# A change to a kernel

A Trainium2 kernel in Tile. Each change is traced through the code before it is run; then its result is given, and at the end why.

## The inputs

From the reference program:

~~~python
kernel_name = 'mk_flamingo_gated_d2_seqx_r8_573f72'
~~~

The reference program's inputs, by name, type and shape:

~~~text
x: float32 [8, 128, 512]
ctx_4096: float32 [8, 128, 512]
mask_BxSxS2_bk0: bool [8, 128, 128]
g_xattn: float32 [2]
g_ffn: float32 [2]
L0_xattn_position_bias: float32 [32, 128, 128]
L0_xattn_ln_weight: float32 [512]
L0_xattn_w_q: float32 [4096, 512]
L0_xattn_w_k: float32 [4096, 512]
L0_xattn_w_v: float32 [4096, 512]
L0_xattn_w_out: float32 [512, 4096]
L0_ffn_qweight: int32 [64, 512]
L0_ffn_qzeros: int32 [4, 64]
L0_ffn_scales: float32 [4, 512]
L0_ffn_bias: float32 [512]
L1_xattn_Wq_w: float32 [512, 512]
L1_xattn_Wq_b: float32 [512]
L1_xattn_Wk_w: float32 [512, 512]
L1_xattn_Wk_b: float32 [512]
L1_xattn_fn_w: float32 [512]
L1_xattn_qn_w: float32 [512]
L1_xattn_kn_w: float32 [512]
L1_ffn_base_W: float32 [512, 512]
L1_ffn_base_b: float32 [512]
L1_ffn_router_W: float32 [15, 512]
L1_ffn_router_b: float32 [15]
L1_ffn_A: float32 [8, 16, 512]
L1_ffn_B: float32 [8, 512, 16]
L1_ffn_expert_map: int32 [15]
~~~

## The kernel

This version passes the check below.

~~~python
from contextlib import ExitStack
import concourse.bass as bass
import concourse.tile as tile
from concourse import mybir
from concourse.masks import make_identity
from concourse._compat import with_exitstack
F32 = mybir.dt.float32
F32R = mybir.dt.float32r
I32 = mybir.dt.int32
U8 = mybir.dt.uint8
AF = mybir.ActivationFunctionType
ALU = mybir.AluOpType
AX = mybir.AxisListType
P = 128
NB = 8
D = 512
NDC = D // P
H = 32
NP = H // 2
NU = 2 * H
HALF = NB // 2
NR = 15
NE = 8
RANK = 16
MASKED = 1e30
BANKS = {"mm": 3, "sc": 2, "tp": 1, "av": 2}
RAWS = 4
VS = 10
ATS = 5
TAGS = {"s": 3, "raw": RAWS, "at": ATS, "wo": 8, "v": VS, "pr": 4, "sel": 4, "k": 1, "q": 1, "pT": 2}
def pipeline(chains):
    chains, running = list(chains), []
    while chains or running:
        if chains:
            running.append(chains.pop(0))
        left = []
        for c in running:
            try:
                next(c)
                left.append(c)
            except StopIteration:
                pass
        running = left
@with_exitstack
def kernel_body(
    ctx: ExitStack,
    tc: tile.TileContext,
    x: bass.AP,
    cx: bass.AP,
    ctxT: bass.AP,
    mask: bass.AP,
    g_xattn: bass.AP,
    g_ffn: bass.AP,
    pbias: bass.AP,
    ln_w: bass.AP,
    wq: bass.AP,
    wk: bass.AP,
    wv: bass.AP,
    wo: bass.AP,
    qweight: bass.AP,
    qzeros: bass.AP,
    scales: bass.AP,
    f0_bias: bass.AP,
    wq1: bass.AP,
    bq1: bass.AP,
    wk1: bass.AP,
    bk1: bass.AP,
    fn_w: bass.AP,
    fn_wp: bass.AP,
    qn_wp: bass.AP,
    kn_wp: bass.AP,
    base_w: bass.AP,
    base_b: bass.AP,
    router_w: bass.AP,
    router_b: bass.AP,
    lora_a: bass.AP,
    lora_b: bass.AP,
    expert_map: bass.AP,
    out: bass.AP,
):
    nc = tc.nc
    sb = ctx.enter_context(tc.tile_pool(name="sb", bufs=1))
    small = ctx.enter_context(tc.tile_pool(name="small", bufs=3))
    psum = ctx.enter_context(tc.tile_pool(name="psum", bufs=1, space=bass.MemoryType.PSUM))
    def keep(shape, name, dtype=F32):
        return sb.tile(shape, dtype, tag=name, name=name)
    def slot(shape, tag, name, bufs, dtype=F32):
        return sb.tile(shape, dtype, tag=tag, name=name, bufs=bufs)
    def ptile(shape, tag, name):
        return psum.tile(shape, F32, tag=tag, name=name, bufs=BANKS[tag])
    def wide(t):
        return t.bitcast(F32)
    def split(high, low, src, low_engine=None):
        nc.scalar.copy(high, src)
        (low_engine or nc.vector).tensor_tensor(low, src, wide(high), ALU.subtract)
    def product(out, terms, start=True, stop=True):
        n = len(terms)
        for i, ((lh, ll), (rh, rl)) in enumerate(terms):
            first, last = start and i == 0, stop and i == n - 1
            nc.tensor.matmul(out, lhsT=lh, rhs=rh, start=first, stop=False)
            nc.tensor.matmul(out, lhsT=lh, rhs=rl, start=False, stop=False)
            nc.tensor.matmul(out, lhsT=ll, rhs=rh, start=False, stop=last)
    raws = {}
    def load(key, src):
        t = slot([P, D], "raw", f"raw_{key}", RAWS)
        nc.sync.dma_start(out=t, in_=src)
        raws[key] = t
    def split_weight(key, tag, bufs, low_engine=None):
        t = raws.pop(key)
        high = slot([P, D], tag, f"{key}_h", bufs, F32R)
        low = slot([P, D], tag, f"{key}_l", bufs, F32R)
        split(high, low, t, low_engine or nc.gpsimd)
        return high, low
    wkqs, wvs, wos, biases = {}, {}, {}, {}
    def plan(u):
        p, r = divmod(u, 4)
        if r % 2 == 0:
            h = u // 2 + 1
            return [("wk", h, wk[:, h]), ("wq", h, wq[:, h])] if h < H else []
        if r == 1:
            if p + 1 == NP:
                return []
            return [(f"wv{j}", p + 1, wv[:, p + 1, 2 * j : 2 * j + 2]) for j in range(2)]
        return [("wo", 2 * p + j, wo[:, 2 * p + j]) for j in range(2)]
    def load_unit(u):
        if u < NU:
            for kind, i, src in plan(u):
                load(f"{kind}_{i}", src)
    def split_unit(u):
        for kind, i, _ in plan(u):
            key = f"{kind}_{i}"
            if kind in ("wk", "wq"):
                wkqs[kind, i] = split_weight(key, "wkq", 8)
            elif kind == "wo":
                wos[i] = split_weight(key, "wo", 8)
            else:
                wvs[i, int(kind[2])] = split_weight(key, "wv", 8)
    def load_bias(g):
        if g < H // 4:
            t = slot([P, 4, P], "bias", f"bias_{g}", 2)
            nc.sync.dma_start(out=t, in_=pbias[:, g * 4 : (g + 1) * 4])
            biases[g] = t
    cxT = [slot([P, 2, NDC, HALF * P], "cx", f"cxT{i}", 2, F32R) for i in range(2)]
    xqT = [slot([P, 2, NDC, HALF * P], "xq", f"xqT{i}", 2, F32R) for i in range(2)]
    cx_raw = {}
    def load_ctx(half):
        for dc in range(NDC):
            t = slot([P, HALF * P], "v", f"cxraw{half}{dc}", VS)
            nc.sync.dma_start(out=t, in_=ctxT[:, dc, half * HALF * P : (half + 1) * HALF * P])
            cx_raw[half, dc] = t
    def split_ctx(half):
        for dc in range(NDC):
            split(
                cxT[half][:, 0, dc, :], cxT[half][:, 1, dc, :], cx_raw.pop((half, dc)),
                nc.vector if dc % 2 == 0 else nc.gpsimd,
            )
    load("wk_0", wk[:, 0])
    load_ctx(0)
    for j in range(2):
        load(f"wv{j}_0", wv[:, 0, 2 * j : 2 * j + 2])
    xs = [keep([P, D], f"x{b}") for b in range(NB)]
    for b in range(HALF):
        nc.sync.dma_start(out=xs[b], in_=x[b])
    load("wq_0", wq[:, 0])
    gates_in = keep([P, 4], "gates_in")
    nc.sync.dma_start(out=gates_in[:, 0:2], in_=g_xattn.partition_broadcast(P))
    nc.sync.dma_start(out=gates_in[:, 2:4], in_=g_ffn.partition_broadcast(P))
    lnw = keep([P, NDC], "lnw")
    nc.sync.dma_start(out=lnw, in_=ln_w)
    load_ctx(1)
    for b in range(HALF, NB):
        nc.sync.dma_start(out=xs[b], in_=x[b])
    mask_u8 = keep([P, NB, P], "mask_u8", U8)
    nc.sync.dma_start(out=mask_u8, in_=mask.rearrange("b q k -> q b k"))
    load_bias(0)
    ident = keep([P, P], "ident")
    make_identity(nc, ident)
    neghalf = keep([P, NB], "neghalf")
    nc.gpsimd.memset(neghalf, -0.5)
    tg = keep([P, 4], "tg")
    nc.scalar.activation(tg, gates_in, AF.Tanh)
    tgx0, tgx1, tgf0, tgf1 = (tg[:, i : i + 1] for i in range(4))
    def inverse_root(dst, ss, eps):
        nc.gpsimd.tensor_scalar(ss, ss, 1.0 / D, eps, ALU.mult, ALU.add)
        rsqrt(dst, ss)
    def rsqrt(dst, src):
        nc.gpsimd.tensor_tensor(dst, src, neghalf[:, : src.shape[1]], ALU.pow)
    def over_free(w, n=P):
        return w.unsqueeze(2).to_broadcast([P, NDC, n])
    wkqs["wk", 0] = split_weight("wk_0", "wkq", 8)
    split_ctx(0)
    for j in range(2):
        wvs[0, j] = split_weight(f"wv{j}_0", "wv", 8)
    def prep(half):
        bs = range(half * HALF, (half + 1) * HALF)
        mv = small.tile([P, HALF, 2], F32, tag="mv", name=f"mv_{half}")
        for j, b in enumerate(bs):
            st = small.tile([P, 6], F32, tag="st", name=f"st_{b}")
            nc.vector.bn_stats(st, xs[b])
            nc.vector.bn_aggr(mv[:, j, :], st)
        var = mv[:, :, 1]
        ve, r1, ms, r2 = (
            small.tile([P, HALF], F32, tag=n, name=f"{n}_{half}") for n in ("ve", "r1", "ms", "r2")
        )
        nc.vector.tensor_scalar_add(ve, var, 1e-5)
        rsqrt(r1, ve)
        nc.vector.tensor_tensor(ms, var, r1, ALU.mult)
        nc.vector.tensor_tensor(ms, ms, r1, ALU.mult)
        nc.vector.tensor_scalar_add(ms, ms, 1e-5)
        rsqrt(r2, ms)
        for j, b in enumerate(bs):
            h0 = slot([P, D], "s", f"h0_{b}", 3)
            nc.vector.tensor_scalar(
                h0, xs[b], mv[:, j, 0:1], r1[:, j : j + 1], ALU.subtract, ALU.mult
            )
            xq_b = slot([P, D], "t", f"xq_{b}", 1)
            nc.scalar.activation(xq_b, h0, AF.Copy, scale=r2[:, j : j + 1])
            nc.vector.scalar_tensor_tensor(xs[b], h0, tgx0, xs[b], ALU.mult, ALU.add)
            tp = ptile([P, NDC, P], "tp", f"tpx_{b}")
            for dc in range(NDC):
                nc.tensor.transpose(tp[:, dc, :], xq_b[:, bass.ts(dc, P)], ident)
            xw = slot([P, NDC, P], "at", f"xw_{b}", ATS)
            nc.vector.tensor_tensor(xw, tp, over_free(lnw), ALU.mult)
            cols = bass.ts(j, P)
            split(xqT[half][:, 0, :, cols], xqT[half][:, 1, :, cols], xw, nc.gpsimd)
    mneg = keep([P, NB, P], "mneg")
    anykey = keep([P, NB], "anykey")
    def prep_mask():
        nc.vector.tensor_scalar(mneg, mask_u8, -1.0, MASKED, ALU.add, ALU.mult)
        nc.vector.tensor_reduce(anykey, mask_u8, AX.X, ALU.max)
    vs, attns, probs, scored = {}, {}, {}, {}
    def project_v(p, b):
        half, j = divmod(b, HALF)
        ps = ptile([P, 2, 2 * P], "mm", f"psv_{p}_{b}")
        for n in range(2):
            cols = bass.ts(j + n, P)
            product(
                ps[:, n, :],
                [
                    (
                        tuple(cxT[half][:, i, dc, cols] for i in range(2)),
                        tuple(w[:, bass.ts(dc % 2, 2 * P)] for w in wvs[p, dc // 2]),
                    )
                    for dc in range(NDC)
                ],
            )
        vh = slot([P, 2, 2 * P], "v", f"vh_{p}_{b}", VS, F32R)
        vl = slot([P, 2, 2 * P], "v", f"vl_{p}_{b}", VS, F32R)
        split(vh, vl, ps)
        for i in range(2):
            vs[p, b + i] = vh[:, i, :], vl[:, i, :]
    def project(u, what, between=None):
        h, half = divmod(u, 2)
        wh, wl = wkqs[f"w{what}", h]
        src = (xqT if what == "q" else cxT)[half]
        ps = ptile([P, HALF * P], "mm", f"ps{what}_{u}")
        terms = [
            ((wh[:, bass.ts(dc, P)], wl[:, bass.ts(dc, P)]), (src[:, 0, dc, :], src[:, 1, dc, :]))
            for dc in range(NDC)
        ]
        product(ps, terms[:2], stop=False)
        if between is not None:
            between()
        product(ps, terms[2:], start=False)
        t = slot([P, HALF, 2, P], what, f"{what}_{u}", 1, F32R)
        split(t[:, :, 0, :], t[:, :, 1, :], ps.rearrange("p (b t) -> p b t", b=HALF))
        return t
    def add_masks(u):
        h, half = divmod(u, 2)
        s = slot([P, HALF, P], "s", f"s_{u}", 3)
        nc.gpsimd.tensor_tensor(
            s,
            mneg[:, half * HALF : (half + 1) * HALF, :],
            biases[h // 4][:, h % 4, :].unsqueeze(1).to_broadcast([P, HALF, P]),
            ALU.add,
        )
        return s
    def both(out, lhs, rhs):
        for i in range(2):
            nc.tensor.matmul(out, lhsT=lhs[i], rhs=rhs, start=(i == 0), stop=(i == 1))
    def scores(u, q, k, s):
        half = u % 2
        bs = slice(half * HALF, (half + 1) * HALF)
        for i in range(2):
            ps = ptile([P, 2, 2, P], "sc", f"sc_{u}_{i}")
            for j in range(2):
                b = 2 * i + j
                both(ps[:, j], (q[:, b, 0, :], q[:, b, 1, :]), k[:, b].rearrange("p i t -> p (i t)"))
            for part in range(2):
                two = s[:, 2 * i : 2 * i + 2, :]
                nc.vector.tensor_tensor(two, ps[:, :, part, :], two, ALU.add)
        nm = small.tile([P, HALF], F32, tag="nm", name=f"nm_{u}")
        nc.vector.tensor_reduce(nm, s, AX.X, ALU.max, negate=True)
        sm = small.tile([P, HALF], F32, tag="sm", name=f"sm_{u}")
        for j in range(HALF):
            nc.scalar.activation(
                s[:, j, :], s[:, j, :], AF.Exp, bias=nm[:, j : j + 1], accum_out=sm[:, j : j + 1]
            )
        rs = small.tile([P, HALF], F32, tag="rs", name=f"rs_{u}")
        nc.vector.reciprocal(rs, sm)
        nc.vector.tensor_tensor(rs, rs, anykey[:, bs], ALU.mult)
        nc.vector.tensor_tensor(s, s, rs.unsqueeze(2).to_broadcast([P, HALF, P]), ALU.mult)
        probs[u] = s
    def transpose_probs(u):
        s = probs.pop(u)
        tp = ptile([P, HALF, P], "tp", f"tpp_{u}")
        for j in range(HALF):
            nc.tensor.transpose(tp[:, j, :], s[:, j, :], ident)
        t = slot([P, HALF, 2, P], "pT", f"pT_{u}", 2, F32R)
        split(t[:, :, 0, :], t[:, :, 1, :], tp)
        probs[u] = t
    def attend(u):
        h, half = divmod(u, 2)
        pT = probs.pop(u)
        cols = bass.ts(h % 2, P)
        a = slot([P, 2, HALF, P], "at", f"a_{u}", ATS, F32R)
        ah, al = a[:, 0], a[:, 1]
        t = slot([P, HALF, P], "t", f"t_{u}", 1)
        for i in range(2):
            two = slice(2 * i, 2 * i + 2)
            av = ptile([P, 2, 2, P], "av", f"av_{u}_{i}")
            for j in range(2):
                b = 2 * i + j
                vh, vl = vs[h // 2, half * HALF + b]
                both(av[:, j], (vh[:, cols], vl[:, cols]), pT[:, b].rearrange("p i t -> p (i t)"))
            nc.scalar.copy(ah[:, two], av[:, :, 0, :])
            nc.vector.tensor_tensor(t[:, two], av[:, :, 0, :], wide(ah[:, two]), ALU.subtract)
            nc.vector.tensor_tensor(al[:, two], av[:, :, 1, :], t[:, two], ALU.add)
        attns[h, half] = ah, al
    cols_all = keep([P, NB, 60], "cols")
    places = {}
    def col(name, b, n=1):
        if name not in places:
            places[name] = sum(m for _, m in places.values()), n
        at, n = places[name]
        assert at + n <= 60
        return cols_all[:, b, at : at + n]
    def add_to_x(b, ps, factor, then=None):
        out = {} if then is None else {"accum_out": col(f"sum{then}", b)}
        nc.vector.scalar_tensor_tensor(xs[b], ps, factor, xs[b], ALU.mult, ALU.add, **out)
    def project_out(p, b):
        half, j = divmod(b, HALF)
        ps = ptile([P, D], "mm", f"pso_{p}_{b}")
        product(
            ps,
            [
                (tuple(a[:, j, :] for a in attns[h, half]), wos[h])
                for h in (2 * p, 2 * p + 1)
            ],
        )
        add_to_x(b, ps, tgx0, "h1" if p == NP - 1 else None)
    def load_cx(b):
        t = slot([P, D], "cxb", f"cxb_{b}", 2)
        nc.sync.dma_start(out=t, in_=cx[b])
        return t
    def context_norms(b):
        t = load_cx(b)
        r = rcs[:, b : b + 1]
        nc.scalar.activation(t, t, AF.Square, accum_out=r)
        nc.vector.tensor_scalar(r, r, 1.0 / D, 1e-6, ALU.mult, ALU.add)
        rsqrt(r, r)
    def unpack_weights():
        qw = slot([P, D], "bias", "qw", 2, I32)
        sc = slot([P, D], "cxb", "scl", 2)
        qz = keep([P, 64], "qz", I32)
        for half in range(2):
            nc.sync.dma_start(out=qw[bass.ts(half, 64), :], in_=qweight)
            for g in range(4):
                rows = bass.ds(half * 64 + g * 16, 16)
                nc.sync.dma_start(out=qz[rows, :], in_=qzeros[g].partition_broadcast(16))
                nc.sync.dma_start(out=sc[rows, :], in_=scales[g].partition_broadcast(16))
        zi = slot([P, 64, 8], "raw", "zi", RAWS, I32)
        for j in range(8):
            nc.vector.tensor_scalar(
                zi[:, :, j], qz, 4 * j, 15, ALU.logical_shift_right, ALU.bitwise_and
            )
        zf = slot([P, D], "cxb", "zf", 2)
        nc.vector.tensor_scalar_add(zf, zi.rearrange("p c j -> p (c j)"), 1.0)
        parts = []
        for jj in range(NDC):
            wi = slot([P, D], "raw", f"wi_{jj}", RAWS, I32)
            for half in range(2):
                rows = bass.ts(half, 64)
                nc.vector.tensor_scalar(
                    wi[rows, :],
                    qw[rows, :],
                    4 * (4 * half + jj),
                    15,
                    ALU.logical_shift_right,
                    ALU.bitwise_and,
                )
            w = slot([P, D], "raw", f"wf_{jj}", RAWS)
            nc.vector.tensor_tensor(w, wi, zf, ALU.subtract)
            nc.gpsimd.tensor_tensor(w, w, sc, ALU.mult)
            high = slot([P, D], "wv", f"wfh{jj}", 8, F32R)
            low = slot([P, D], "wv", f"wfl{jj}", 8, F32R)
            split(high, low, w)
            parts.append((high, low))
        return parts
    rcs = keep([P, NB], "rcs")
    fnw_p, knw, qnw = (keep([P, NDC], n) for n in ("fnw_p", "knw", "qnw"))
    for t, src in ((fnw_p, fn_wp), (knw, kn_wp), (qnw, qn_wp)):
        nc.sync.dma_start(out=t, in_=src)
    load_unit(0)
    for u in range(NU + 1):
        p, r = divmod(u, 4)
        load_unit(u + 1)
        if u < NU:
            if u % 8 == 3:
                load_bias(u // 8 + 1)
            split_unit(u)
            k = project(u, "k")
        if p > 0:
            project_out(p - 1, 2 * r)
        if u == 0:
            project_v(0, 0)
            project_v(0, 2)
            prep(0)
            wkqs["wq", 0] = split_weight("wq_0", "wkq", 8)
            split_ctx(1)
        elif u == 1:
            project_v(0, 4)
            prep(1)
        elif u == 2:
            project_v(0, 6)
        elif r == 3 and p + 1 < NP:
            project_v(p + 1, 0)
        elif r < 3 and p < NP:
            project_v(p, 2 + 2 * r)
        turn = (lambda: transpose_probs(u - 1)) if u > 0 else None
        if u < NU:
            q = project(u, "q", turn)
        else:
            turn()
        if p > 0:
            project_out(p - 1, 2 * r + 1)
        if u == 0:
            prep_mask()
        if 8 <= u < 8 + NB:
            context_norms(u - 8)
        if u == NU - 5:
            w_ffn = unpack_weights()
        if u < NU:
            s = add_masks(u)
        if u > 0:
            attend(u - 1)
        if u < NU:
            scores(u, q, k, s)
    for b in range(2, NB):
        project_out(NP - 1, b)
    def load_row(name, src):
        t = slot([P, D], "v", name, VS)
        nc.sync.dma_start(out=t, in_=src.partition_broadcast(P))
        return t
    def load_small(shape, name, src, dtype=F32):
        t = keep(shape, name, dtype)
        nc.sync.dma_start(out=t, in_=src)
        return t
    bk = load_row("bk", bk1)
    bias0 = load_row("bias0", f0_bias)
    bq = load_row("bq", bq1)
    bb = load_row("bb", base_b)
    fnw = load_row("fnw", fn_w)
    def load_matrix(name, src, tag, scale=None, beside=None, low_engine=None):
        parts = []
        for dc in range(NDC):
            load(f"{name}{dc}", src[:, dc, :])
            t = raws.pop(f"{name}{dc}")
            n = D if beside is None else D + beside.shape[2]
            high = slot([P, n], tag, f"{name}h{dc}", 8, F32R)
            low = slot([P, n], tag, f"{name}l{dc}", 8, F32R)
            if scale is None:
                split(high[:, :D], low[:, :D], t, low_engine or nc.gpsimd)
            else:
                c = scale[:, dc : dc + 1]
                nc.scalar.activation(high, t, AF.Copy, scale=c)
                nc.vector.scalar_tensor_tensor(low, t, c, wide(high), ALU.mult, ALU.subtract)
            if beside is not None:
                split(high[:, D:], low[:, D:], beside[:, dc, :])
            parts.append((high, low))
        return parts
    wk1_p = load_matrix("wk1", wk1, "wkq", fnw_p)
    qkn = keep([P, NDC], "qkn")
    nc.vector.tensor_tensor(qkn, qnw, knw, ALU.mult)
    nc.vector.tensor_scalar(bias0, bias0, tgf0, None, ALU.mult)
    nc.vector.tensor_scalar(bb, bb, tgf1, None, ALU.mult)
    def transposed(b, name, src):
        tp = ptile([P, NDC, P], "av", f"tp{name}_{b}")
        for dc in range(NDC):
            nc.tensor.transpose(tp[:, dc, :], src[:, bass.ts(dc, P)], ident)
        return tp
    def work(b, name, tag, shape=(P, D), dtype=F32):
        return slot(list(shape), tag, f"{name}_{b}", TAGS[tag], dtype)
    def parts_of(b, name, src):
        t = work(b, name, "at", (P, NDC, 2, P), F32R)
        split(t[:, :, 0, :], t[:, :, 1, :], src)
        return t
    def layernorm(b, name, gate=None):
        negm = col(f"nm{name}", b)
        nc.scalar.mul(negm, col(f"sum{name}", b), -1.0 / D)
        t = work(b, name, "s")
        src, dst = xs[b], t
        if name == "h1":
            dst = t.rearrange("p (jj a r) -> p r a jj", jj=NDC, a=2)
            src = src.rearrange("p (r a jj) -> p r a jj", a=2, jj=NDC)
        nc.scalar.activation(dst, src, AF.Identity, bias=negm)
        ss = col(f"ss{name}", b)
        nc.scalar.activation(work(b, f"junk{name}", "k"), xs[b], AF.Square, bias=negm, accum_out=ss)
        yield
        r = col(f"r{name}", b)
        inverse_root(r, ss, 1e-5)
        rg = r
        if gate is not None:
            rg = col(f"rg{name}", b)
            nc.gpsimd.tensor_tensor(rg, r, gate, ALU.mult)
        tp = transposed(b, name, t)
        hT = parts_of(b, f"{name}T", tp)
        yield
        return hT, r, rg
    def add_row(b, row):
        for n in range(2):
            cols = bass.ts(n, D // 2)
            nc.gpsimd.tensor_tensor(xs[b][:, cols], xs[b][:, cols], row[:, cols], ALU.add)
    def dense(b, name, hT, ws):
        ps = ptile([P, D], "mm", f"ps{name}_{b}")
        product(ps, [((hT[:, dc, 0, :], hT[:, dc, 1, :]), ws[dc]) for dc in range(NDC)])
        return ps
    def inverse_rms(b, name, src):
        junk = work(b, f"junk{name}", "q")
        ss = col(f"ss{name}", b)
        nc.scalar.activation(junk, src, AF.Square, accum_out=ss)
        r = col(f"ir{name}", b)
        inverse_root(r, ss, 1e-6)
        return r
    kTs = [slot([P, NDC, HALF, 2, P], "xq", f"kT{i}", 2, F32R) for i in range(2)]
    fns = {}
    def keys(b):
        half, j = divmod(b, HALF)
        ps = ptile([P, D], "mm", f"psk_{b}")
        cols = bass.ts(j, P)
        product(
            ps,
            [
                (tuple(cxT[half][:, i, dc, cols] for i in range(2)), wk1_p[dc])
                for dc in range(NDC)
            ],
        )
        k = work(b, "k", "s")
        nc.vector.scalar_tensor_tensor(k, ps, rcs[:, b : b + 1], bk, ALU.mult, ALU.add)
        yield
        r2 = inverse_rms(b, "k", k)
        yield
        nc.scalar.activation(k, k, AF.Copy, scale=r2)
        yield
        tp = transposed(b, "k", k)
        kw = work(b, "kw", "pT", (P, NDC, P))
        nc.vector.tensor_tensor(kw, tp, over_free(qkn), ALU.mult)
        split(kTs[half][:, :, j, 0, :], kTs[half][:, :, j, 1, :], kw)
        yield
    def values(b):
        half, j = divmod(b, HALF)
        if j == 0:
            fns[half] = slot([P, 2, HALF, D], "cx", f"fn{half}", 2, F32R)
        t = load_cx(b)
        nc.vector.scalar_tensor_tensor(t, t, rcs[:, b : b + 1], fnw, ALU.mult, ALU.mult)
        split(fns[half][:, 0, j, :], fns[half][:, 1, j, :], t)
    def ffn0(b):
        hT, _, rg = yield from layernorm(b, "h1", tgf0)
        add_row(b, bias0)
        ps = dense(b, "f0", hT, w_ffn)
        add_to_x(b, ps, rg, "h2")
        yield
    def xattn1(b):
        half, j = divmod(b, HALF)
        hT, rh, _ = yield from layernorm(b, "h2")
        ps = dense(b, "q", hT, wq1_p)
        q = work(b, "q", "wo")
        nc.vector.scalar_tensor_tensor(q, ps, rh, bq, ALU.mult, ALU.add)
        r = inverse_rms(b, "q", q)
        nc.gpsimd.tensor_scalar_mul(r, r, float(D) ** -0.5)
        yield
        tp = transposed(b, "q", q)
        qT = parts_of(b, "qT", tp)
        yield
        sc = ptile([P, 2, P], "sc", f"s1_{b}")
        for n in range(2 * NDC):
            fc, i = divmod(n, 2)
            nc.tensor.matmul(
                sc.rearrange("p i t -> p (i t)"),
                lhsT=qT[:, fc, i, :],
                rhs=kTs[half][:, fc, j].rearrange("p i t -> p (i t)"),
                start=(n == 0),
                stop=(n == 2 * NDC - 1),
            )
        p = work(b, "p1", "wo", (P, P))
        nc.scalar.copy(p, sc[:, 0, :])
        nc.vector.tensor_tensor(p, sc[:, 1, :], p, ALU.add)
        nm = col("nm1", b)
        nc.vector.tensor_reduce(nm, p, AX.X, ALU.max, negate=True)
        nc.vector.tensor_tensor(nm, nm, r, ALU.mult)
        yield
        sm = col("sm1", b)
        nc.scalar.activation(p, p, AF.Exp, bias=nm, scale=r, accum_out=sm)
        rs = col("rs1", b)
        nc.vector.reciprocal(rs, sm)
        nc.vector.tensor_tensor(rs, rs, tgx1, ALU.mult)
        yield
        tp = ptile([P, P], "tp", f"tpp1_{b}")
        nc.tensor.transpose(tp, p, ident)
        pT = work(b, "pT1", "v", (P, 2, P), F32R)
        split(pT[:, 0, :], pT[:, 1, :], tp)
        yield
        av = ptile([P, D], "mm", f"av1_{b}")
        product(av, [((pT[:, 0, :], pT[:, 1, :]), (fns[half][:, 0, j, :], fns[half][:, 1, j, :]))])
        add_to_x(b, av, rs, "h3")
        yield
    NS = (D + NR + 1) // 2
    def ffn1(b):
        hT, rh, rg = yield from layernorm(b, "h3", tgf1)
        add_row(b, bb)
        pss = [ptile([P, NS], "mm", f"o{i}_{b}") for i in range(2)]
        for i in (1, 0):
            product(
                pss[i],
                [
                    (
                        (hT[:, dc, 0, :], hT[:, dc, 1, :]),
                        tuple(w[:, i * NS : (i + 1) * NS] for w in bw[dc]),
                    )
                    for dc in range(NDC)
                ],
            )
        pr = work(b, "pr", "pr", (P, 2, NR))
        p, left = pr[:, 0, :], pr[:, 1, :]
        nc.vector.scalar_tensor_tensor(
            p, pss[1][:, D - NS : D - NS + NR], rh, rb, ALU.mult, ALU.add
        )
        nm = col("nmr", b)
        nc.vector.tensor_reduce(nm, p, AX.X, ALU.max, negate=True)
        sm = col("smr", b)
        nc.scalar.activation(p, p, AF.Exp, bias=nm, accum_out=sm)
        o = work(b, "out", "raw")
        for i, n in ((1, D - NS), (0, NS)):
            cols = slice(i * NS, i * NS + n)
            nc.vector.scalar_tensor_tensor(
                o[:, cols], pss[i][:, :n], rg, xs[b][:, cols], ALU.mult, ALU.add
            )
        rs = col("rsr", b)
        nc.vector.reciprocal(rs, sm)
        nc.vector.tensor_tensor(rs, rs, rh, ALU.mult)
        nc.vector.tensor_scalar(p, p, rs, None, ALU.mult)
        top = col("top", b, 8)
        nc.vector.max(top, p)
        nc.vector.match_replace(left, top, p, -1.0)
        sel = work(b, "sel", "sel", (P, NR))
        nc.vector.scalar_tensor_tensor(sel, left, 0.0, p, ALU.is_lt, ALU.mult)
        hp = ptile([P, 2, P], "sc", f"la_{b}")
        for n in range(2 * NDC):
            dc, i = divmod(n, 2)
            nc.tensor.matmul(
                hp.rearrange("p i t -> p (i t)"),
                lhsT=la[:, i, dc, :],
                rhs=hT[:, dc].rearrange("p i t -> p (i t)"),
                start=(n == 0),
                stop=(n == 2 * NDC - 1),
            )
        hw = work(b, "hw", "wo", (P, P))
        nc.scalar.copy(hw, hp[:, 0, :])
        nc.vector.tensor_tensor(hw, hp[:, 1, :], hw, ALU.add)
        yield
        tp = ptile([P, P], "tp", f"tps_{b}")
        nc.tensor.transpose(tp[:NR], sel, ident)
        selT = work(b, "selT", "wo", (P, P))[:NR]
        nc.scalar.copy(selT, tp[:NR])
        yield
        we = ptile([P, P], "tp", f"we_{b}")
        nc.tensor.matmul(we, lhsT=onehot, rhs=selT, start=True, stop=True)
        nc.vector.scalar_tensor_tensor(hw, we, 2.0, hw, ALU.mult, ALU.mult)
        hws = work(b, "hws", "v", (P, 2, P), F32R)
        split(hws[:, 0, :], hws[:, 1, :], hw)
        yield
        ps = ptile([P, D], "mm", f"lb_{b}")
        product(ps, [((hws[:, 0, :], hws[:, 1, :]), (lb[:, 0, :], lb[:, 1, :]))])
        nc.vector.scalar_tensor_tensor(o, ps, tgf1, o, ALU.mult, ALU.add)
        nc.sync.dma_start(out=out[b], in_=o)
        yield
    pipeline(keys(b) for b in range(NB))
    pipeline(ffn0(b) for b in range(NB))
    wq1_p = load_matrix("wq1", wq1, "wkq", low_engine=nc.vector)
    for b in range(NB):
        values(b)
    rw_f = keep([P, NDC, NR + 1], "rw_f")
    nc.gpsimd.memset(rw_f, 0.0)
    nc.sync.dma_start(out=rw_f[:, :, :NR], in_=router_w)
    bw = load_matrix("bw", base_w, "wv", beside=rw_f)
    la_raw = slot([P, NDC, P], "wo", "la_raw", 8)
    nc.sync.dma_start(out=la_raw, in_=lora_a)
    la = slot([P, 2, NDC, P], "at", "la", ATS, F32R)
    split(la[:, 0], la[:, 1], la_raw, nc.gpsimd)
    lb_raw = slot([P, D], "wo", "lb_raw", 8)
    nc.sync.dma_start(out=lb_raw, in_=lora_b)
    lb = slot([P, 2, D], "at", "lb", ATS, F32R)
    split(lb[:, 0, :], lb[:, 1, :], lb_raw, nc.gpsimd)
    rb = keep([P, NR], "rb")
    nc.sync.dma_start(out=rb, in_=router_b.partition_broadcast(P))
    em_i = load_small([NR, 1], "em_i", expert_map.unsqueeze(1), I32)
    em_f = keep([NR, 1], "em_f")
    nc.vector.tensor_copy(em_f, em_i)
    e_i = work(0, "e_i", "wo", (P, NE, RANK), I32)[:NR]
    nc.gpsimd.iota(e_i, pattern=[[1, NE], [0, RANK]], base=0, channel_multiplier=0)
    onehot = keep([NR, NE * RANK], "onehot")
    nc.vector.tensor_copy(onehot, e_i.rearrange("n e r -> n (e r)"))
    nc.vector.tensor_scalar(onehot, onehot, em_f, None, ALU.is_equal)
    pipeline(xattn1(b) for b in range(NB))
    pipeline(ffn1(b) for b in range(NB))
def kernel(**inputs):
    import numpy as _np
    import concourse.bacc as _bacc
    import concourse.tile as _tile
    from concourse import mybir as _mybir
    from concourse.bass_utils import run_bass_kernel_spmd as _run
    a = {k: _np.asarray(v) for k, v in inputs.items()}
    def rows(w):
        return w.T.reshape(NDC, P, -1).transpose(1, 0, 2)
    def heads(w, n):
        return w.reshape(n, -1, NDC, P).transpose(3, 0, 2, 1)
    def column(v):
        return v.reshape(NDC, P).T
    cx = a["ctx_4096"]
    laid = {
        "x": a["x"],
        "cx": cx,
        "cxT": rows(cx.reshape(NB * P, D)),
        "mask": a["mask_BxSxS2_bk0"],
        "g_xattn": a["g_xattn"],
        "g_ffn": a["g_ffn"],
        "pbias": a["L0_xattn_position_bias"].transpose(1, 0, 2),
        "ln_w": column(a["L0_xattn_ln_weight"]),
        "wq": heads(a["L0_xattn_w_q"], H),
        "wk": heads(a["L0_xattn_w_k"], H),
        "wv": heads(a["L0_xattn_w_v"], NP),
        "wo": a["L0_xattn_w_out"].reshape(D, H, P).transpose(2, 1, 0),
        "qweight": a["L0_ffn_qweight"],
        "qzeros": a["L0_ffn_qzeros"],
        "scales": a["L0_ffn_scales"],
        "f0_bias": a["L0_ffn_bias"],
        "wq1": rows(a["L1_xattn_Wq_w"]),
        "bq1": a["L1_xattn_Wq_b"],
        "wk1": rows(a["L1_xattn_Wk_w"]),
        "bk1": a["L1_xattn_Wk_b"],
        "fn_w": a["L1_xattn_fn_w"],
        "fn_wp": column(a["L1_xattn_fn_w"]),
        "qn_wp": column(a["L1_xattn_qn_w"]),
        "kn_wp": column(a["L1_xattn_kn_w"]),
        "base_w": rows(a["L1_ffn_base_W"]),
        "base_b": a["L1_ffn_base_b"],
        "router_w": rows(a["L1_ffn_router_W"]),
        "router_b": a["L1_ffn_router_b"],
        "lora_a": rows(a["L1_ffn_A"].reshape(NE * RANK, D)),
        "lora_b": a["L1_ffn_B"].transpose(0, 2, 1).reshape(NE * RANK, D),
        "expert_map": a["L1_ffn_expert_map"],
    }
    nc = _bacc.Bacc("TRN2", target_bir_lowering=False, num_devices=1, dynamic_dma_scratch_size=1024)
    arrays, args = {}, []
    for name, v in laid.items():
        v = _np.ascontiguousarray(v)
        arrays[f"in_{name}_dram"] = v
        args.append(
            nc.dram_tensor(
                f"in_{name}_dram", v.shape, _mybir.dt.from_np(v.dtype), kind="ExternalInput"
            ).ap()
        )
    args.append(nc.dram_tensor("out_0_dram", (NB, P, D), F32, kind="ExternalOutput").ap())
    with _tile.TileContext(nc) as tc:
        kernel_body(tc, *args)
    r = _run(nc, [arrays], core_ids=[0])
    return r.results[0]["out_0_dram"]
~~~

## The check

Each version is built for the chip and then run in the instruction-level simulator with its race detector on. The run must end, and the outputs must be finite and agree with the reference within bounds. A version can fail by a data race, a semaphore race, a deadlock, NaN or inf, wrong values, a read of memory that it has not written, or a refusal by the build. The simulator fills memory that was never written with NaN and refuses most reads of bytes that still belong to an earlier tile. Tile gives a tile its slot at its first write; tiles of one tag take their slots in the order in which the code first writes them, while other ready work may be reordered; a deadlock over slots is found when the kernel is built.

## Change 1, to the kernel above

~~~diff
--- before.py
+++ after.py
@@ -401,53 +401,6 @@
     fnw_p, knw, qnw = (keep([P, NDC], n) for n in ("fnw_p", "knw", "qnw"))
     for t, src in ((fnw_p, fn_wp), (knw, kn_wp), (qnw, qn_wp)):
         nc.sync.dma_start(out=t, in_=src)
-    load_unit(0)
-    for u in range(NU + 1):
-        p, r = divmod(u, 4)
-        load_unit(u + 1)
-        if u < NU:
-            if u % 8 == 3:
-                load_bias(u // 8 + 1)
-            split_unit(u)
-            k = project(u, "k")
-        if p > 0:
-            project_out(p - 1, 2 * r)
-        if u == 0:
-            project_v(0, 0)
-            project_v(0, 2)
-            prep(0)
-            wkqs["wq", 0] = split_weight("wq_0", "wkq", 8)
-            split_ctx(1)
-        elif u == 1:
-            project_v(0, 4)
-            prep(1)
-        elif u == 2:
-            project_v(0, 6)
-        elif r == 3 and p + 1 < NP:
-            project_v(p + 1, 0)
-        elif r < 3 and p < NP:
-            project_v(p, 2 + 2 * r)
-        turn = (lambda: transpose_probs(u - 1)) if u > 0 else None
-        if u < NU:
-            q = project(u, "q", turn)
-        else:
-            turn()
-        if p > 0:
-            project_out(p - 1, 2 * r + 1)
-        if u == 0:
-            prep_mask()
-        if 8 <= u < 8 + NB:
-            context_norms(u - 8)
-        if u == NU - 5:
-            w_ffn = unpack_weights()
-        if u < NU:
-            s = add_masks(u)
-        if u > 0:
-            attend(u - 1)
-        if u < NU:
-            scores(u, q, k, s)
-    for b in range(2, NB):
-        project_out(NP - 1, b)
     def load_row(name, src):
         t = slot([P, D], "v", name, VS)
         nc.sync.dma_start(out=t, in_=src.partition_broadcast(P))
@@ -479,7 +432,6 @@
                 split(high[:, D:], low[:, D:], beside[:, dc, :])
             parts.append((high, low))
         return parts
-    wk1_p = load_matrix("wk1", wk1, "wkq", fnw_p)
     qkn = keep([P, NDC], "qkn")
     nc.vector.tensor_tensor(qkn, qnw, knw, ALU.mult)
     nc.vector.tensor_scalar(bias0, bias0, tgf0, None, ALU.mult)
@@ -684,7 +636,54 @@
         nc.vector.scalar_tensor_tensor(o, ps, tgf1, o, ALU.mult, ALU.add)
         nc.sync.dma_start(out=out[b], in_=o)
         yield
-    pipeline(keys(b) for b in range(NB))
+    load_unit(0)
+    for u in range(NU):
+        p, r = divmod(u, 4)
+        load_unit(u + 1)
+        if u % 8 == 3:
+            load_bias(u // 8 + 1)
+        split_unit(u)
+        k = project(u, "k")
+        if p > 0:
+            project_out(p - 1, 2 * r)
+        if u == 0:
+            project_v(0, 0)
+            project_v(0, 2)
+            prep(0)
+            wkqs["wq", 0] = split_weight("wq_0", "wkq", 8)
+            split_ctx(1)
+        elif u == 1:
+            project_v(0, 4)
+            prep(1)
+        elif u == 2:
+            project_v(0, 6)
+        elif r == 3 and p + 1 < NP:
+            project_v(p + 1, 0)
+        elif r < 3:
+            project_v(p, 2 + 2 * r)
+        q = project(u, "q", (lambda: transpose_probs(u - 1)) if u > 0 else None)
+        if p > 0:
+            project_out(p - 1, 2 * r + 1)
+        if u == 0:
+            prep_mask()
+        if 8 <= u < 8 + NB:
+            context_norms(u - 8)
+        if u == NU - 5:
+            w_ffn = unpack_weights()
+        s = add_masks(u)
+        if u > 0:
+            attend(u - 1)
+        scores(u, q, k, s)
+    ks = [keys(b) for b in range(NB)]
+    for b in range(HALF):
+        project_out(NP - 1, b)
+    transpose_probs(NU - 1)
+    wk1_p = load_matrix("wk1", wk1, "wkq", fnw_p)
+    next(ks[0])
+    attend(NU - 1)
+    for b in range(HALF, NB):
+        project_out(NP - 1, b)
+    pipeline(ks)
     pipeline(ffn0(b) for b in range(NB))
     wq1_p = load_matrix("wq1", wq1, "wkq", low_engine=nc.vector)
     for b in range(NB):
~~~

### Trace

1. Hunks in diff order.
 - Hunk 1 removes the main loop over `u` and the trailing `project_out(NP - 1, b)` from their place before `load_row`. Tags that the moved loop uses include "v", "wkq", "wv", "wo", "raw", "bias", "s", "at", "pT", "t", and PSUM tags "mm", "sc", "tp", "av".
 - Hunk 2 removes `wk1_p = load_matrix(...)` from before `qkn`. Tags "raw" and "wkq".
 - Hunk 3 puts the loop after the definition of `ffn1`, as `range(NU)` instead of `range(NU + 1)`. It unrolls the last trip by hand, creates `ks` as a list of generators, advances `ks[0]` once before `attend(NU - 1)`, then calls `pipeline(ks)`.
 - Unmoved, and so now ahead of the loop: the five `load_row` calls, the `qkn`, `bias0` and `bb` arithmetic, and the `tile()` calls of `kTs`.

2. Names after the move. `keys` reads `wk1_p` as a closure variable. `ks = [keys(b) ...]` only creates generators, whose bodies start at `next`. `wk1_p` is assigned before `next(ks[0])`. `w_ffn` is assigned at u = 59, before `ffn0` runs. `rcs`, `qnw`, `knw`, `tgf0` and `tgf1` are all bound and written before the moved arithmetic. No unbound name.

3. The unrolled last trip. With NU = 64, u = 63 has p = 15, r = 3, and calls `project_out(14, 6)` and `project_out(14, 7)`. `attend(62)` also runs in that trip, so `attns[30, 0]` and `attns[31, 0]` exist. `project_out(15, b)` for b = 0..3 reads exactly half 0 of heads 30 and 31. For b = 4..7 it needs `attns[31, 1]`, which `attend(63)` writes just before. Each b is added once, and `"h1"` sums are still taken at p = NP - 1. The lambda over `u` is called inside `project` in the same trip, so it sees the right `u`. Indices close.

4. Does the early advance of `ks[0]` break the generator? The first `next` runs the product into an "mm" tile and writes `k` in tag "s", then stops at the first `yield`. `pipeline(ks)` resumes it from there. It finishes one step earlier than before, and `pipeline` handles `StopIteration`. `cxT` and `rcs[:, 0:1]` are complete (`context_norms(0)` at u = 8). Closed.

5. `kTs` in tag "xq", two slots. The `tile()` calls now precede the loop, which first writes `xqT`. A slot is given at the first write, so `xqT[0]` and `xqT[1]` take the slots in `prep`, and `kT0` takes one at the split in `keys`, after every q projection is in the code. Closed by the first-write rule.

6. Tag "v", `VS = 10` slots. First writes in the new code order:
 - `cxraw00..03`, `cxraw10..13`: 8 tiles.
 - `bk`, `bias0`, `bq`, `bb`, `fnw`: 5 tiles, each written by the DMA in `load_row`.
 - `vh_0_0`, `vl_0_0`, `vh_0_2`, `vl_0_2`, `vh_0_4`, `vl_0_4`, and so on.
 
 In the code before the change, the five rows came after the last `vh`/`vl`. Now they come first. The question is how long they hold their slots.

7. Last readers of the five rows. `bk` is read in `keys(b)` up to b = 7. `bias0` is read by `add_row` in `ffn0`. `fnw` is read in `values`. `bq` is read in `xattn1`, and `bb` in `ffn1`. Every one of these stands after the loop. They also depend on it: `keys` needs `wk1_p` in "wkq" slots, which come after all the `wk`/`wq` weights in that tag. `ffn0`, `xattn1` and `ffn1` work on `xs[b]`, which holds every `project_out`. `fnw` is read by `values`, whose split writes `fn` tiles in tag "cx", after `cxT` is released by the last use in `keys`. So none can be released before the loop is finished.

8. Slots left for the loop: 10 - 5 = 5, once the `cxraw` tiles are gone. `split_ctx(0)` frees four, which lets `bq`, `bb` and `fnw` in; at that point 4 `cxraw1` + 5 rows leave 1 free slot. `vh_0_0` takes it. `vl_0_0` waits for a `cxraw1` tile to go. `split_ctx(1)` does not depend on V, so if the scheduler may run it ahead, four more slots come free. Then `vl_0_0`, `vh_0_2`, `vl_0_2` and `vh_0_4` take them. All 5 are in use.

9. Now `vl_0_4` (u = 1, `project_v(0, 4)`) needs a sixth. What frees one? `vs[0, 0]` and `vs[0, 1]` are read through `vs[h // 2, half * HALF + b]` with h // 2 = 0 and half = 0, that is in `attend(0)` (head 0) and `attend(2)` (head 1). The same two calls read `vh_0_2` and `vl_0_2`. `vh_0_4` is read by `attend(1)` and `attend(3)`. So the earliest release of any of the five comes after `attend(2)`.

10. Could `attend(2)` be scheduled ahead of `vl_0_4`? `attend(2)` first writes `a_2` (tag "at"), `t_2` (tag "t", 1 slot) and `av_2_0` (tag "av"). Tiles of one tag are first written in code order, so `a_1`, `t_1` and `av_1_i` come before them. `t_2` in the single "t" slot also needs `t_1` finished. `attend(1)` has u = 1, half = 1, and reads `vs[0, 4..7]`, both high and low: `both(av[:, j], (vh[:, cols], vl[:, cols]), ...)`. It needs `vl_0_4`, and also `vh_0_6`, `vl_0_6` behind it in the tag.
 
 The cycle: `vl_0_4` waits for a slot released by matmuls of `attend(2)`; these write `av_2_0`, which comes in its tag after `av_1_1` of `attend(1)`; `av_1_1` needs `vh_0_6`, which comes behind `vl_0_4` in "v". Reordering of other work cannot open it, since the order within "av" and "v" is fixed.

11. Check of the need against the constant. One pair p needs 4 calls of `project_v` with 2 tiles each, so 8 live tiles; `VS = 10` gives one call of slack. Five is below 8, which agrees with step 10. If `split_ctx(1)` could not pass `vl_0_0`, the jam would come sooner, with the same result.

12. Remaining places. Row contents are not overwritten early, since their slots are held. "raw" in the loop is unaffected by the move, and `wk1` loads follow the last `wo` pieces. "wkq" has 8 slots for the 8 `wk1` parts, freed as the last projections end. In "s", `k_0` follows `s_63`, and its slot comes from earlier `s` tiles. No new tag or larger tile is introduced, so no space sum is called for. No new operand kind appears on any engine.

13. Weighing. Steps 2 to 5 close. Steps 6 to 11 give a slot cycle in tag "v" that holds on every schedule, and it is met when the kernel is built, before any value is computed. The argument rests on the first-write and in-tag order rules. The forecast is a deadlock.

Verdict before the run: it deadlocks (chance of passing: 3 in 100).

### Result

The version deadlocked.

~~~text
DeadlockException: Deadlock detected!
Tile bias_2_1870 (needed by I-1871, InstDMACopy from kernel.py::141) is waiting for a slot of tag 'bias' of pool 'sb' (bufs=2); all of that tag's slots are held by bias_0_115, bias_1_733.
Tile vl_0_4_452 (needed by I-454, InstTensorTensor from kernel.py::95) is waiting for a slot of tag 'v' of pool 'sb' (bufs=10); all of that tag's slots are held by bb_162, bias0_158, bk_156, bq_160, fnw_164, vh_0_0_229, vh_0_2_258, vh_0_4_451, vl_0_0_230, vl_0_2_259.
Tile wq_3_h_865 (needed by I-867, InstTensorCopy from kernel.py::94) is waiting for a slot of tag 'wkq' of pool 'sb' (bufs=8); all of that tag's slots are held by wk_2_h_607, wk_2_l_608, wk_3_h_861, wk_3_l_862, wq_1_h_184, wq_1_l_185, wq_2_h_611, wq_2_l_612.
Tile s_6_1238 (needed by I-1239, InstTensorTensor from kernel.py::271) is waiting for a slot of tag 's' of pool 'sb' (bufs=3); all of that tag's slots are held by s_3_812, s_4_954, s_5_1096.
Tile psq_3_788 (needed by I-789, InstMatmult from kernel.py::100) is waiting for a slot of tag 'mm' of pool 'psum' (bufs=3); all of that tag's slots are held by psv_0_4_426, psv_0_6_631, psv_1_0_759.
Tile raw_wq_5_1285 (needed by I-1286, InstDMACopy from kernel.py::106) is waiting for a slot of tag 'raw' of pool 'sb' (bufs=4); all of that tag's slots are held by raw_wk_4_999, raw_wk_5_1283, raw_wq_3_731, raw_wq_4_1001.
If the tiles on a line above must be live at the same time, raise bufs= for their tag or give some of them another tag.
  line 773, in kernel: with _tile.TileContext(nc) as tc:
~~~

## Trying a fix

Steps 6 to 10 of the trace found this fault: in the message's 'v' line, bk, bias0, bq, bb and fnw hold five of ten slots, and vl_0_4 waits. The row loads must follow the loop, with the scaling of bias0 and bb that reads them.

~~~diff
--- before.py
+++ after.py
@@ -410,9 +410,4 @@
         nc.sync.dma_start(out=t, in_=src)
         return t
-    bk = load_row("bk", bk1)
-    bias0 = load_row("bias0", f0_bias)
-    bq = load_row("bq", bq1)
-    bb = load_row("bb", base_b)
-    fnw = load_row("fnw", fn_w)
     def load_matrix(name, src, tag, scale=None, beside=None, low_engine=None):
         parts = []
@@ -435,6 +430,4 @@
     qkn = keep([P, NDC], "qkn")
     nc.vector.tensor_tensor(qkn, qnw, knw, ALU.mult)
-    nc.vector.tensor_scalar(bias0, bias0, tgf0, None, ALU.mult)
-    nc.vector.tensor_scalar(bb, bb, tgf1, None, ALU.mult)
     def transposed(b, name, src):
         tp = ptile([P, NDC, P], "av", f"tp{name}_{b}")
@@ -675,4 +668,11 @@
             attend(u - 1)
         scores(u, q, k, s)
+    bk = load_row("bk", bk1)
+    bias0 = load_row("bias0", f0_bias)
+    bq = load_row("bq", bq1)
+    bb = load_row("bb", base_b)
+    fnw = load_row("fnw", fn_w)
+    nc.vector.tensor_scalar(bias0, bias0, tgf0, None, ALU.mult)
+    nc.vector.tensor_scalar(bb, bb, tgf1, None, ALU.mult)
     ks = [keys(b) for b in range(NB)]
     for b in range(HALF):
~~~

The loop again has all ten "v" slots. After attend(62), only four V tiles of pair 15 remain for attend(63), so five rows make nine of ten. bk is bound and loaded before next(ks[0]). The other early first writes, such as k_0 in "s" and wk1 parts in "wkq", wait only for uses that precede them. No tag or size changes. The main risk is a second deadlock that the first one hid in the hand-unrolled tail. Chance of passing: 92 in 100.

The patched version passed the check.

The pass confirms that the moved rows no longer jam tag "v", and that the hand-written tail and the early `next(ks[0])` run; the patched version was not run on a chip. The patch cures the fault for the check and gives up only the row loads ahead of the loop. "must follow the loop" is too strong: a tag of their own would also keep them off the V slots, if space allows.

## Why change 1 failed

The deciding rule, a slot at the first write and first writes of one tag in code order, is stated in the check. Before the change it protected these lines: the rows were written after the last `vh`/`vl`, so they could hold slots of tag "v" past the loop without taking any from it. The message confirms the holders; its other lines are likely consequences of this jam.

On a chip. The build stops while the instructions are being ordered, so no program exists and nothing reaches a chip.

The trace in hindsight. The forecast was right. Steps 7 to 10 decided it. Step 2 has one false clause: `rcs` is bound before the arithmetic on `qkn`, `bias0` and `bb` but is not written before it, since `context_norms` writes it inside the loop, which now comes later. The slip is harmless, because that arithmetic does not read `rcs`. Step 8 left open whether `split_ctx(1)` could pass the waiting V tiles. The message settles that it did, since no `cxraw` tile holds a slot and `vh_0_4` does. The closings of steps 2 to 4 on the hand-written last trip and the early `next(ks[0])` were not run in the failing version. The patched version keeps that tail and passes.

To carry over. When a block is moved past first writes of tiles that share its slot tag, list the tag's first writes in the new code order. Subtract from the slots the tiles first written before the block whose last reader stands after it, and compare the slots left with the tiles that the block must have live at once.
